# A change to a kernel

A Trainium2 kernel in raw Bass. Each change is traced through the code before it is run; then its result is given, and at the end why.

## The inputs

From the reference program:

~~~python
kernel_name = 'mk_vit_tower_d1_tok_img1024_r4_0c5a11'
~~~

The reference program's inputs, by name, type and shape:

~~~text
x: float32 [16, 3, 96, 96]
L0_tok_weight: float32 [256, 768]
L0_tok_class_token: float32 [1, 1, 256]
L0_tok_pos_embedding: float32 [1, 1, 256]
L0_attn_Wqkv: float32 [256, 768]
L0_attn_Wout: float32 [256, 256]
L0_attn_bout: float32 [256]
L0_ffn_w_q: float32 [256, 512]
L0_ffn_w_k: float32 [256, 512]
L0_ffn_w_gate: float32 [256, 64]
L0_ffn_value_experts: float32 [8, 8, 256, 64]
L0_ffn_output_experts: float32 [8, 8, 64, 256]
~~~

## The kernel

This version passes the check below. Parts that the changes do not touch are left out, as marked.

~~~python
from contextlib import ExitStack
import numpy as np
import concourse.bass as bass
from concourse import mybir
from concourse.alu_op_type import AluOpType as ALU
ACT = mybir.ActivationFunctionType
AX = mybir.AxisListType.X
F32 = mybir.dt.float32
F32R = mybir.dt.float32r
BF16 = mybir.dt.bfloat16
U8 = mybir.dt.uint8
P = 128
B, CH, IMG, PATCH = 16, 3, 96, 16
SIDE = IMG // PATCH
NPATCH = SIDE * SIDE
S = NPATCH + 1
D = 256
KC = D // P
DIN = PATCH * PATCH * CH
DC = DIN // P
T = B * S
GI = 3
G = -(-B // GI)
R = GI * S
RL = -(-R // 16) * 16
TP = G * R
NT = -(-T // P)
HALF = T // 2
NH1, DH1 = 16, 16
PAIRS = NH1 // 2
JP = 4
RT = 2
JS = JP // RT
BI = 4
NB = B // BI
UN = KC * BI
NH2, DH2, NE = 8, 64, 8
C2 = NH2 // 2
OEU = 4
NOU = C2 * NE // OEU
MEU = 2
NMU = C2 * NE // MEU
NMR = 4
TI = [range(t * P // S, (min((t + 1) * P, T) - 1) // S + 1) for t in range(NT)]
TI_MAX = max(len(i) for i in TI)
TROWS = [min(P, T - t * P) for t in range(NT)]
ROUND = 12582912.0
Q_EPS = 1e-5
BIG = 3.0e38
_C = {}
_w = 0
for _n, _k in (("ident", 128), ("cos", S), ("sin", S), ("par", 4 + JS), ("keep", S), ("cbias", S),
               ("blk2", 32), ("blk", NT * TI_MAX), ("rank", NE), ("rowsel", 2 * R), ("hsel", NH2)):
    _C[_n] = (_w, _w + _k)
    _w += _k
NCONST = _w
def shape_constants():
    c = np.zeros((P, NCONST), np.float32)
    def put(name, a):
        c[:a.shape[0], _C[name][0]:_C[name][0] + a.shape[1]] = a
    r = np.arange(P)
    put("ident", np.eye(P, dtype=np.float32))
    i = ((r % DH1) // 2).astype(np.float32)
    theta = np.power(np.float32(10000.0), np.float32(-2.0) * (i - np.float32(1.0)) / np.float32(DH1))
    ang = (np.arange(S, dtype=np.float32)[None, :] * theta[:, None].astype(np.float32)).astype(np.float32)
    put("cos", np.cos(ang))
    put("sin", np.sin(ang) * np.where(r % 2 == 0, -1.0, 1.0)[:, None].astype(np.float32))
    scale2 = DH2 ** -0.5
    put("par", np.stack([(r // DH1) % 2 == 0, (r // DH1) % 2 == 1, (r < DH2) * scale2, (r >= DH2) * scale2]
                    + [r // 32 % JS == j for j in range(JS)], 1))
    r2, k2 = np.arange(2 * S), np.arange(S)
    put("keep", ((r2 % S)[:, None] <= k2[None, :]).astype(np.float32))
    put("cbias", np.where(k2[None, :] > (r2 % S)[:, None], -BIG, 0.0).astype(np.float32))
    put("blk2", ((r2 // S)[:, None] == np.arange(32)[None, :] // DH1).astype(np.float32))
    put("blk", np.concatenate([(t * P + r)[:, None] // S == t * P // S + np.arange(TI_MAX)[None, :]
                               for t in range(NT)], 1).astype(np.float32))
    put("rank", np.tile(np.arange(NE, 0, -1, dtype=np.float32), (P, 1)))
    rows = np.zeros((3, 2 * R), np.float32)
    rows[0, :R] = 1.0
    rows[1, :R] = np.arange(R) % S == 0
    rows[2, R:] = 1.0
    put("rowsel", rows)
    put("hsel", (np.arange(NH2 * NE)[:, None] // NE == np.arange(NH2)[None, :]).astype(np.float32))
    return c
def bcast(ap, axis, n):
    v = ap.unsqueeze(axis)
    shape = list(v.shape)
    shape[axis] = n
    return v.to_broadcast(shape)
def vit_block(nc, x, tokw, vecs, consts, wqkv, wout, w2, ve, oe, mask_rows, out):
    with ExitStack() as ctx:
        def sem(name):
            return ctx.enter_context(nc.semaphore(name))
        def sbuf(stack, name, shape, dt=F32, side="left"):
            return stack.enter_context(nc.sbuf_tensor(name, shape, dt, side=side))
# ... lines 96 to 105 left out
        NVR = 2
# ... lines 107 to 109 left out
        stat6 = sbuf(ctx, "stat6", [R, 2, 6])
        mv = sbuf(ctx, "mv", [R, 2, G, 2])
        lnv = sbuf(ctx, "lnv", [R, 2, G])
        rstd = sbuf(ctx, "rstd", [R, 2, G])
        xhat = sbuf(ctx, "xhat", [R, 2, D])
        first = ExitStack()
        proj = ExitStack()
        wqhi = sbuf(proj, "wqhi", [P, 5, KC, D], F32R, "right")
        wqlo = sbuf(proj, "wqlo", [P, 5, KC, D], F32R, "right")
        x1hi = sbuf(proj, "x1hi", [P, KC, TP], F32R, "right")
        x1lo = sbuf(proj, "x1lo", [P, KC, TP], F32R, "right")
        x1hi2 = sbuf(proj, "x1hi2", [P, KC, B, 2, S], F32R, "right")
        x1lo2 = sbuf(proj, "x1lo2", [P, KC, B, 2, S], F32R, "right")
        wo = sbuf(first, "wo", [P, KC, D])
        biasb = sbuf(first, "biasb", [R, 2, D])
        tok = ExitStack()
        xp = sbuf(tok, "xp", [RL, G, DIN])
        sqjunk = sbuf(tok, "sqjunk", [R, 2, DIN])
        NQB = 3
        qb = sbuf(tok, "qb", [R, NQB, DIN], BF16)
        qT = sbuf(tok, "qT", [P, 2, DC, R + 1], BF16)
        tw = sbuf(tok, "tw", [P, DC * D])
        tern = sbuf(tok, "tern", [P, DC * D], BF16)
        vrow = sbuf(tok, "vrow", [3, D])
        wqraw = sbuf(tok, "wqraw", [P, 5, KC, D])
        w2raw = sbuf(tok, "w2raw", [P, KC, W2C])
        small = sbuf(tok, "small", [P, 8])
        amax = sbuf(tok, "amax", [R, G])
        ssq = sbuf(tok, "ssq", [R, G])
        msq = sbuf(tok, "msq", [R, G])
        rrms = sbuf(tok, "rrms", [R, G])
# ... lines 141 to 145 left out
        tok.close()
        ropet = sbuf(first, "ropet", [P, 2, HALF])
        ropex = sbuf(first, "ropex", [P, 2, HALF])
        qun = sbuf(first, "qun", [P, KC, B, JS, S])
        kun = sbuf(first, "kun", [P, KC, B, 2, S])
        qrot = sbuf(first, "qrot", [P, KC, B, JS, S])
        krot = sbuf(first, "krot", [P, KC, B, 2, S])
        vblk = sbuf(first, "vblk", [2 * S, B, PAIRS, 2, DH1])
        proj.close()
        soft = ExitStack()
        en = sbuf(soft, "en", [2 * S, 2, 2, RT, KC, 2, JS, S], F32, "right")
        ed = sbuf(soft, "ed", [2 * S, RT, KC, BI, JS, S], F32, "right")
        rden = sbuf(soft, "rden", [P, UN * S], F32, "right")
# ... lines 159 to 186 left out
        q2 = sbuf(qk, "q2", [P, C2, B, 2, S])
        k2 = sbuf(qk, "k2", [P, C2, T])
        qk.close()
        NOR, NOE = 4, 2
        def oe_units(name, n, dt):
            return [sbuf(last, f"{name}{u}", [P, OEU, D], dt) for u in n]
# ... lines 193 to 198 left out
        RAW = [0] + [(u - 1) % 2 for u in range(1, NOU)]
        w2s.close()
        NGR = 3
        ot = sbuf(last, "ot", [P, T], F32, "right")
        oT = sbuf(last, "oT", [P, 2, 2, T], F32R, "right")
        gx = sbuf(last, "gx", [P, NGR, 2, 2, HALF], F32R, "right")
        ps = ctx.enter_context(nc.psum_tensor("ps", [P, 8, 512], F32))
        x_in = [sem(f"x_in{g}") for g in range(G)]
        tokw_in, const_in, vec_in, wqkv_in, w2_in, wout_in = (
            sem(n) for n in ("tokw_in", "const_in", "vec_in", "wqkv_in", "w2_in", "wout_in"))
        ve_in = [sem(f"ve_in{e}") for e in range(NVR)]
        oe_in = [sem(f"oe_in{e}") for e in range(NOR)]
        mask_out = sem("mask_out")
        mask_in = [sem(f"mask_in{w}") for w in range(NMR)]
        out_done = sem("out_done")
        names = """pool_setup ident_ready bias_ps bias_sb wabs tot_ps wscale clip_t tern_pre tern_ready sq_done msq_ready rrms_ready
            qpar amaxed yround_ready qb_ready qT_ps qT_sb proj_ps h0_ready lnv_ready rstd_ready xhat_ready x1T_ps x1hi_ready
            x1lo_ready x1_twice wqhi_ready wqlo_ready w2hi_ready w2lo_ready act_read rope_t proj1_ps qT2_sb
            s_ps exp_ready en_ready pv_ps den_ps rden_ready yT_ready yT_pad op_ps h0b_ready h1_ready x2T_ps x2hi_ready
            x2lo_ready qk2_ps qk2_ready gate_ps ez_ready gchain gm_ready gmT_ps gmThi_ready gmTlo_ready maskT_ready gateb_ps gateb_ready
            s2_ps sc_ready sub_ready e2_ready schain rs_ready p2_ready pt_ps pv0_ps g0_ready pv2_ps ot_ready glo_ready ptb_ready vehi_ready velo_ready ve_ps sel0_ready sel_ready
            v2_ready oT_hi oThi_ready oTlo_ready g_ready main_ps oehi_ready oelo_ready acc_done out_ready qchain lnchain""".split()
        sm = {n: sem(n) for n in names}
        def cols(name, rows=P):
            a, b = _C[name]
            return cst[0:rows, a:b]
        def images(g):
            return min(GI, B - g * GI)
        def split3(pe, o, lhi, llo, rhi, rlo, start, stop):
            pe.matmul(o, llo, rhi, start=start, stop=False)
            pe.matmul(o, lhi, rlo, start=False, stop=False)
            return pe.matmul(o, lhi, rhi, start=False, stop=stop)
        NV = B // 2
        def qk_set(hf, c):
            return [("qk", hf, c, kind) for kind in range(4)]
        PJ = qk_set(0, 0) + qk_set(0, 1) + [("v", m, 0, 0) for m in range(NV // 2)] + qk_set(1, 0)
        PJ += [("v", m, 0, 0) for m in range(NV // 2, NV)] + qk_set(1, 1)
        NPJ, NEARLY = len(PJ), KC * 4
        PJB = [6, 7, 4, 5] + [0, 1, 2, 3] + [4, 5, 6, 7] + [0, 1, 2, 3] + [4, 5, 6, 7] + [4, 5, 6, 7]
        PJPREV = [max([m for m in range(n) if PJB[m] == PJB[n]], default=-1) for n in range(NPJ)]
        QSTEPS = 5
        def act_reads(n):
            return len([j for j in PJ[:n + 1] if j[0] == "v" or j[3] % 2 == 0])
        def rope_reads(n):
            return QSTEPS * len([j for j in PJ[:n - PJ[n][3] % 2] if j[0] == "qk" and j[3] % 2 == 0]) + 2
        QK2 = [(hf, c, kind) for hf in range(2) for c in range(C2) for kind in "kq"]
        PV_AT = 1
        PVB = [4 + 2 * ((c - 1) % 2) for c in range(C2)]
        NOP = (NB - 1) * BI * S // R
        OPB = [(4 + g // 2, g % 2 * D) if g < NOP else (1, (g - NOP) * D) for g in range(G)]
        D_ORDER = [("turn", 0), ("turn", 1), ("turn", 2), ("gate", 0), ("qk", 0), ("out", 4), ("out", 5),
# ... lines 250 to 253 left out
        GATES = [range(t, min(t + 2, NT)) for t in range(0, NT, 2)]
        LAST = (NE - 1) * NT
        JOBS = [(e, t, 0, NH2) for e in range(NE - 1) for t in range(NT)]
        JOBS += [(NE - 1, t, k, k + NH2 // 2) for k in (0, NH2 // 2) for t in range(NT)]
        NJ = len(JOBS)
        JBANK = [4 + n % 4 for n in range(NJ)]
        JPREV = [max([m for m in range(n) if JBANK[m] == JBANK[n]], default=-1) for n in range(NJ)]
        OE_EARLY = [NT * (NVR + 1) + 3, NT * (NVR + 2) + 3, LAST - 1]
        SOFT = [NT - 1 + NT * g for g in range(G)]
        LAG_MAX, LAG_SUM, LAG_TURN = 1, 4, 8
        TILE_G = [TI[t][-1] // GI for t in range(NT)]
        def soft_at(n, lag):
            return [g for g in range(G) if SOFT[g] + lag == n]
        def turn_at(n):
            return [t for t in range(NT) if SOFT[TILE_G[t]] + LAG_TURN == n]
        def groups_of(t):
            return -(-min((t + 1) * P, T) // R)
        block = ctx.enter_context(nc.Block())
        @block.sync
        def _(sp):
# ... lines 274 to 286 left out
            def ve_load(e):
                sp.wait_ge(sm["vehi_ready"], e - NVR + 1)
                sp.wait_ge(sm["velo_ready"], e - NVR + 1)
                sp.dma_start(veraw[:, e % NVR], ve[e]).then_inc(ve_in[e % NVR], 16)
            def oe_load(u):
                before = [v for v in range(u) if RAW[v] == RAW[u]]
                if before:
                    sp.wait_ge(sm["oehi_ready"], before[-1] + 1)
                    sp.wait_ge(sm["oelo_ready"], before[-1] + 1)
                sp.dma_start(oeraw[RAW[u]][:], oe[u]).then_inc(oe_in[u % NOR], 16)
            def mask_load(w):
                if w >= NMR:
                    sp.wait_ge(sm["glo_ready"], MEU * (w - NMR + 1))
                c, e = w * MEU // NE, w * MEU % NE
                for p_ in range(2):
                    r0 = (2 * c + p_) * NE + e
                    sp.dma_start(maskb[p_ * DH2:(p_ + 1) * DH2, w % NMR],
                                 bcast(mask_rows[r0:r0 + MEU], 0, DH2)).then_inc(mask_in[w % NMR], 16)
            ve_load(NVR)
            sp.wait_ge(sm["maskT_ready"], NT)
# ... lines 307 to 331 left out
        def _(pool):
# ... lines 333 to 335 left out
            def qkv_lo(b):
                pool.wait_ge(sm["wqhi_ready"], b + 1)
                pool.tensor_tensor(wqlo[:, b], wqraw[:, b], wqhi[:, b].bitcast(F32),
                                   ALU.subtract).then_inc(sm["wqlo_ready"], 1)
# ... lines 340 to 343 left out
            def w2_lo(n):
                pool.wait_ge(sm["w2hi_ready"], n + 1)
                part = slice(n % 2 * W2C // 2, (n % 2 + 1) * W2C // 2)
                pool.tensor_tensor(w2lo[:, n // 2, part], w2raw[:, n // 2, part], w2hi[:, n // 2, part].bitcast(F32),
                                   ALU.subtract).then_inc(sm["w2lo_ready"], 1)
# ... lines 349 to 356 left out
            for g in range(G):
                pool.wait_ge(sm["xhat_ready"], g + 1)
                pool.tensor_tensor(h[:, g], h[:, g], biasb[:, 1], ALU.add).then_inc(sm["h0b_ready"], 1)
            def ve_lo(e):
                if e >= NVR:
                    pool.wait_ge(sm["ve_ps"], NT * (e - NVR + 1))
                pool.wait_ge(sm["vehi_ready"], e + 1)
                pool.tensor_tensor(velo[:, e % NVR], veraw[:, e % NVR], vehi[:, e % NVR].bitcast(F32),
                                   ALU.subtract).then_inc(sm["velo_ready"], 1)
            for e in range(NVR):
                ve_lo(e)
            pool.wait_ge(const_in, 16)
            pool.tensor_copy(gate_sel[:], bcast(cols("hsel", NH2 * NE), 2, DH2)).then_inc(sm["pool_setup"], 1)
            for g in range(G):
                pool.wait_ge(sm["lnv_ready"], G + g + 1)
                pool.tensor_tensor(rstd[:, 1, g:g + 1], lnv[:, 1, g:g + 1], half_neg[0:R, 0:1],
                                   ALU.pow).then_inc(sm["rstd_ready"], 1)
            def less_max(g):
                k, n = g % 2, C2 * images(g)
                pool.wait_ge(sm["sc_ready"], g + 1)
                pool.tensor_tensor(sc[:, k, 0:n], sc[:, k, 0:n], bcast(mx2[:, k, 0:n], 2, S),
                                   ALU.subtract).then_inc(sm["sub_ready"], 1)
            def probabilities(g):
                k, ni = g % 2, images(g)
                n = C2 * ni
                pool.wait_ge(sm["rs_ready"], g + 1)
                pool.tensor_tensor(prob[:, :, g * R:g * R + ni * S].rearrange("p c (i s) -> p c i s", s=S),
                                   pe2[:, k, 0:n].rearrange("p (c i) s -> p c i s", c=C2),
                                   bcast(rs2[:, k, 0:n].rearrange("p (c i) -> p c i", c=C2), 3, S),
                                   ALU.mult).then_inc(sm["p2_ready"], 1)
            def oe_lo(u):
                pool.wait_ge(sm["oehi_ready"], u + 1)
                pool.tensor_tensor(oelo[u % NOR][:], oeraw[RAW[u]][:], oehi[u % NOR][:].bitcast(F32),
                                   ALU.subtract).then_inc(sm["oelo_ready"], 1)
            for n in range(NJ):
# ... lines 392 to 399 left out
                if n >= LAST:
# ... lines 401 to 403 left out
                    pool.tensor_tensor(v2[0:m, t, hs], v2[0:m, t, hs], bcast(gtop[0:m, t, hs], 2, DH2),
                                       ALU.mult).then_inc(sm["v2_ready"], 1)
        @block.scalar
        def _(act):
            def square(g):
                act.wait_ge(x_in[g], 16)
                if g >= 2:
                    act.wait_ge(sm["sq_done"], g - 1)
                act.activation(sqjunk[:, g % 2], xp[0:R, g], ACT.Square,
                               accum_out=ssq[:, g:g + 1]).then_inc(sm["sq_done"], 1)
            def round_up(g):
                act.wait_ge(sm["qpar"], g // GI + 1)
                act.activation(xp[0:R, g], xp[0:R, g], ACT.Copy, bias=ROUND,
                               scale=qsc[:, g:g + 1]).then_inc(sm["yround_ready"], 1)
            def quantised_T(g):
                act.wait_ge(sm["qT_ps"], g + 1)
                act.wait_ge(sm["proj_ps"], g - 1)
                src = ps[:, g % 2, :].bitcast(BF16)[:, 0:DC * (R + 1)].rearrange("p (c t) -> p c t", c=DC)
                act.activation(qT[:, g % 2, :, 0:R], src[:, :, 0:R], ACT.Copy).then_inc(sm["qT2_sb"], 1)
            def x1_hi(g):
                act.wait_ge(sm["x1T_ps"], g + 1)
                act.activation(x1hi[:, :, g * R:(g + 1) * R],
                               ps[:, 4 + g % 2, 0:KC * R].rearrange("p (c t) -> p c t", c=KC),
                               ACT.Copy).then_inc(sm["x1hi_ready"], 1)
            def wq_hi(b):
                act.wait_ge(wqkv_in, 16)
                act.activation(wqhi[:, b], wqraw[:, b], ACT.Copy).then_inc(sm["wqhi_ready"], 1)
            def w2_hi(n):
                part = slice(n % 2 * W2C // 2, (n % 2 + 1) * W2C // 2)
                act.wait_ge(w2_in, 16)
                act.activation(w2hi[:, n // 2, part], w2raw[:, n // 2, part], ACT.Copy).then_inc(sm["w2hi_ready"], 1)
# ... lines 435 to 486 left out
            def x1_pairs(hf):
                tc, im = slice(hf * HALF, (hf + 1) * HALF), slice(hf * B // 2, (hf + 1) * B // 2)
                for once, twice in ((x1hi, x1hi2), (x1lo, x1lo2)):
                    src = once[:, :, tc].bitcast(F32).rearrange("p c (i s) -> p c i s", s=S)
                    for p_ in range(2):
                        act.activation(twice[:, :, im, p_], src, ACT.Copy).then_inc(sm["x1_twice"], 1)
            def exps(b, kind):
                if kind == 0 and b >= 2:
                    act.wait_ge(sm["pv_ps"], b - 1)
                if kind == 1 and b >= 1:
                    act.wait_ge(sm["den_ps"], b)
                for t in range(2):
                    act.wait_ge(sm["s_ps"], 4 * b + 2 * kind + t + 1)
                    src = ps[0:2 * S, 2 * t:2 * t + 2, 0:KC * 2 * JS * S]
                    if kind == 0:
                        dst = en[:, b % 2, t].rearrange("p r c i j s -> p r (c i j s)")
                    else:
                        src = src.rearrange("p r (c x) -> p r c x", c=KC)
                        dst = ed[:, :, :, 2 * t:2 * t + 2].rearrange("p r c i j s -> p r c (i j s)")
                    act.activation(dst, src, ACT.Exp, scale=DH1 ** -0.5).then_inc(sm["exp_ready"], 1)
            for n in range(NPJ):
                proj_read(n)
# ... lines 509 to 512 left out
            def ve_hi(e):
                act.wait_ge(ve_in[e % NVR], 16 * (e // NVR + 1))
                if e >= NVR:
                    act.wait_ge(sm["ve_ps"], NT * (e - NVR + 1))
                act.activation(vehi[:, e % NVR], veraw[:, e % NVR], ACT.Copy).then_inc(sm["vehi_ready"], 1)
# ... lines 518 to 522 left out
            def x2_hi(g):
                act.wait_ge(sm["x2T_ps"], g + 1)
                src = ps[:, 2 + g % 2, 0:2 * KC * R].rearrange("p (a c t) -> p a c t", a=2, c=KC)
                act.activation(h1T[:, :, g * R:(g + 1) * R], src[:, 1], ACT.Copy)
                act.activation(x2hi[:, :, g * R:(g + 1) * R], src[:, 0], ACT.Copy).then_inc(sm["x2hi_ready"], 1)
            def exp_gate(t):
                act.wait_ge(sm["gate_ps"], t + 1)
                act.activation(ez[0:TROWS[t], t], ps[0:TROWS[t], t % 2, 0:NH2 * NE], ACT.Exp,
                               scale=-1.0).then_inc(sm["ez_ready"], 1)
            def qk2_evac(n):
                hf, c, kind = QK2[n]
                act.wait_ge(sm["qk2_ps"], n + 1)
                src, col = ps[:, 4 + n % 4, 0:HALF], slice(hf * HALF, (hf + 1) * HALF)
                if kind == "k":
                    act.activation(k2[:, c, col], src, ACT.Copy).then_inc(sm["qk2_ready"], 1)
                else:
                    for p_ in range(2):
                        ins = act.activation(q2[:, c, 8 * hf:8 * hf + 8, p_], src.rearrange("p (i s) -> p i s", s=S),
                                             ACT.Copy, scale=cols("par")[:, 2 + p_:3 + p_])
                    ins.then_inc(sm["qk2_ready"], 1)
# ... lines 543 to 549 left out
            def first_expert(g):
                act.wait_ge(sm["ve_ps"], g + 1)
                act.activation(v2[0:TROWS[g], g].rearrange("p a b -> p (a b)"), ps[0:TROWS[g], 4 + g % 4, :],
                               ACT.Copy).then_inc(sm["sel0_ready"], 1)
            def exp2(g):
                act.wait_ge(sm["sub_ready"], g + 1)
                if g >= 2:
                    act.wait_ge(sm["p2_ready"], g - 1)
                n = C2 * images(g)
                act.activation(pe2[:, g % 2, 0:n], sc[:, g % 2, 0:n], ACT.Exp).then_inc(sm["e2_ready"], 1)
            def gmT_evac(g):
                act.wait_ge(sm["gmT_ps"], g + 1)
                act.activation(gmThi[:, g * P:g * P + TROWS[g]], ps[0:NH2 * NE, g % 2, 0:TROWS[g]],
                               ACT.Copy).then_inc(sm["gmThi_ready"], 1)
            def spread_p(t):
                m = TROWS[t]
                act.wait_ge(sm["pt_ps"], t + 1)
                src = ps[0:m, t % 2, 0:NH2 * S].rearrange("p (h s) -> p h s", h=NH2)
                for j in range(len(TI[t])):
                    ins = act.activation(ptb[0:m, t, :, j], src, ACT.Copy,
                                         scale=cols("blk", m)[:, t * TI_MAX + j:t * TI_MAX + j + 1])
                ins.then_inc(sm["ptb_ready"], 1)
            def oe_hi(u):
                act.wait_ge(oe_in[u % NOR], 16 * (u // NOR + 1))
                if u >= NOR:
                    act.wait_ge(sm["main_ps"], OEU * (u - NOR + 1))
                act.activation(oehi[u % NOR][:], oeraw[RAW[u]][:], ACT.Copy).then_inc(sm["oehi_ready"], 1)
# ... lines 577 to 594 left out
            def oT_hi(c):
                act.wait_ge(sm["ot_ready"], c)
                if c >= 2:
                    act.wait_ge(sm["glo_ready"], (c - 1) * NE)
                act.activation(oT[:, c % 2, 0], ot[:], ACT.Copy).then_inc(sm["oThi_ready"], 1)
# ... lines 600 to 604 left out
        def _(dve):
            count = {}
            def step(name, ins):
                count[name] = count.get(name, 0) + 1
                ins.then_inc(sm[name], 1)
                dve.wait_ge(sm[name], count[name])
            def absmax(g):
                dve.wait_ge(x_in[g], 16)
                dve.tensor_reduce(amax[:, g:g + 1], xp[0:R, g], AX, ALU.max,
                                  apply_absolute_value=True).then_inc(sm["amaxed"], 1)
            def mean_square(b):
                dve.wait_ge(sm["sq_done"], GI * (b + 1))
                s_ = slice(GI * b, GI * b + GI)
                dve.tensor_scalar(msq[:, s_], ssq[:, s_], 1.0 / DIN, 1e-6, ALU.mult,
                                  ALU.add).then_inc(sm["msq_ready"], 1)
            def quant_scales(b):
                dve.wait_ge(sm["rrms_ready"], b + 1)
                s_ = slice(GI * b, GI * b + GI)
                step("qchain", dve.tensor_tensor(amn[:, s_], amax[:, s_], rrms[:, s_], ALU.mult))
                step("qchain", dve.tensor_scalar(amc[:, s_], amn[:, s_], Q_EPS, None, ALU.max))
                step("qchain", dve.reciprocal(iam[:, s_], amc[:, s_]))
                dve.scalar_tensor_tensor(out=qsc[:, s_], in0=rrms[:, s_], scalar=127.0, in1=iam[:, s_],
                                         op0=ALU.mult, op1=ALU.mult).then_inc(sm["qpar"], 1)
                step("qchain", dve.tensor_scalar(dqs[:, s_], amc[:, s_], small[0:R, 3:4], None, ALU.mult))
            for g in range(GI):
                absmax(g)
                if g == 0:
                    dve.wait_ge(tokw_in, 16)
                    dve.tensor_reduce(small[:, 0:1], tw[:], AX, ALU.add,
                                      apply_absolute_value=True).then_inc(sm["wabs"], 1)
            dve.wait_ge(const_in, 16)
            dve.tensor_copy(ident_bf[:], cols("ident")).then_inc(sm["ident_ready"], 1)
            dve.wait_ge(sm["amaxed"], GI)
            mean_square(0)
# ... lines 639 to 645 left out
            def quantised(g):
                dve.wait_ge(sm["yround_ready"], g + 1)
                if g >= NQB:
                    dve.wait_ge(sm["qT_ps"], g - NQB + 1)
                dve.tensor_scalar(qb[:, g % NQB], xp[0:R, g], ROUND, 127.0, ALU.subtract,
                                  ALU.min).then_inc(sm["qb_ready"], 1)
            def quantised_T(g):
                dve.wait_ge(sm["qT_ps"], g + 1)
                src = ps[:, g % 2, :].bitcast(BF16)[:, 0:DC * (R + 1)].rearrange("p (c t) -> p c t", c=DC)
                dve.tensor_copy(qT[:, g % 2, :, 0:R], src[:, :, 0:R]).then_inc(sm["qT_sb"], 1)
            def ln_stats(which, g):
                step("lnchain", dve.bn_stats(stat6[:, which], h[:, g]))
                step("lnchain", dve.bn_aggr(mv[:, which, g], stat6[:, which]))
                dve.tensor_scalar(lnv[:, which, g:g + 1], mv[:, which, g, 1:2], 1e-5, None,
                                  ALU.add).then_inc(sm["lnv_ready"], 1)
            def ln_apply(which, g):
                n = which * G + g
                dve.wait_ge(sm["rstd_ready"], n + 1)
                if g >= 2:
                    dve.wait_ge(sm["x2T_ps" if which else "x1T_ps"], g - 1)
                dve.tensor_scalar(xhat[:, g % 2], h[:, g], mv[:, which, g, 0:1], rstd[:, which, g:g + 1],
                                  ALU.subtract, ALU.mult).then_inc(sm["xhat_ready"], 1)
            def embed(g):
                dve.wait_ge(sm["proj_ps"], g + 1)
                if g == 0:
                    dve.wait_ge(sm["bias_sb"], 1)
                step("h0_ready", dve.scalar_tensor_tensor(
                    out=h[:, g], in0=ps[0:R, 2 + g % 2, 0:D], scalar=dqs[:, g:g + 1], in1=biasb[:, 0],
                    op0=ALU.mult, op1=ALU.add))
                ln_stats(0, g)
            def x1_lo(g):
                dve.wait_ge(sm["x1hi_ready"], g + 1)
                tc = slice(g * R, (g + 1) * R)
                dve.tensor_tensor(x1lo[:, :, tc], ps[:, 4 + g % 2, 0:KC * R].rearrange("p (c t) -> p c t", c=KC),
                                  x1hi[:, :, tc].bitcast(F32), ALU.subtract).then_inc(sm["x1lo_ready"], 1)
# ... lines 681 to 712 left out
            def rope(hf, c, kinds=(0, 2)):
                im = slice(hf * B // 2, (hf + 1) * B // 2)
                def by_image(a):
                    return a.rearrange("p (i s) -> p i s", s=S)
                def many(ins):
                    ins.then_inc(sm["rope_t"], 1)
                    count["rope_t"] = count.get("rope_t", 0) + 1
                cos, sin = bcast(cols("cos"), 1, B // 2), bcast(cols("sin"), 1, B // 2)
                for kind in kinds:
                    n, w = PJ.index(("qk", hf, c, kind)), kind // 2
                    own, other = (by_image(ps[:, PJB[m], 0:HALF]) for m in (n, n + 1))
                    tmp, part = by_image(ropet[:, w]), by_image(ropex[:, w])
                    dve.wait_ge(sm["proj1_ps"], n + 2)
                    many(dve.tensor_tensor(part, other, sin, ALU.mult))
                    dve.wait_ge(sm["act_read"], act_reads(n))
                    step("rope_t", dve.tensor_tensor(tmp, own, cos, ALU.mult))
                    step("rope_t", dve.tensor_tensor(tmp, tmp, part, ALU.add))
                    dst, par = (krot, 0) if kind else (qrot, 4)
                    for j in range(2):
                        many(dve.tensor_scalar(dst[:, c, im, j], tmp, cols("par")[:, par + j:par + j + 1], None, ALU.mult))
            def causal(b):
                for t in range(2):
                    dve.wait_ge(sm["exp_ready"], 4 * b + t + 1)
                    v = en[:, b % 2, t].rearrange("p r c i j s -> p (r c i j) s")
                    dve.tensor_tensor(v, v, bcast(cols("keep", 2 * S), 1, 2 * KC * JP),
                                      ALU.mult).then_inc(sm["en_ready"], 1)
            rope(0, 0)
            rope(0, 1)
            rope(1, 0)
            rope(1, 1, (0,))
            causal(0)
            rope(1, 1, (2,))
            dve.wait_ge(sm["proj1_ps"], NPJ)
            dve.memset(yT[:, :, T:TP], 0.0).then_inc(sm["yT_pad"], 1)
            def denominators(b):
                if b:
                    dve.wait_ge(sm["yT_ready"], b)
                dve.wait_ge(sm["den_ps"], b + 1)
                dve.reciprocal(rden[:], ps[:, 5 + 2 * (b % 2), 0:UN * S]).then_inc(sm["rden_ready"], 1)
            def normalise(b):
                dve.wait_ge(sm["rden_ready"], b + 1)
                dve.wait_ge(sm["pv_ps"], b + 1)
                dve.tensor_tensor(yT[:, :, b * BI * S:(b + 1) * BI * S],
                                  ps[:, 4 + 2 * (b % 2), 0:UN * S].rearrange("p (c t) -> p c t", c=KC),
                                  rden[:].rearrange("p (c t) -> p c t", c=KC), ALU.mult).then_inc(sm["yT_ready"], 1)
            for b in range(1, NB - 1):
                causal(b)
                denominators(b - 1)
                normalise(b - 1)
            denominators(NB - 2)
            normalise(NB - 2)
            causal(NB - 1)
            def residual(g):
                dve.wait_ge(sm["op_ps"], g // 2 * 2 + 2)
                dve.wait_ge(sm["h0b_ready"], g + 1)
                step("h1_ready", dve.tensor_tensor(
                    h[:, g], h[:, g], ps[0:R, OPB[g][0], OPB[g][1]:OPB[g][1] + D], ALU.add))
                ln_stats(1, g)
            def x2_lo(g):
                dve.wait_ge(sm["x2hi_ready"], g + 1)
                tc = slice(g * R, (g + 1) * R)
                dve.tensor_tensor(x2lo[:, :, tc], ps[:, 2 + g % 2, 0:KC * R].rearrange("p (c t) -> p c t", c=KC),
                                  x2hi[:, :, tc].bitcast(F32), ALU.subtract).then_inc(sm["x2lo_ready"], 1)
            residual(0)
            residual(1)
            ln_apply(1, 0)
            residual(2)
# ... lines 780 to 783 left out
            x2_lo(2)
            denominators(NB - 1)
            normalise(NB - 1)
            residual(3)
            ln_apply(1, 3)
# ... lines 789 to 795 left out
            def gates(tiles):
                m, n, w = TROWS[tiles[0]], len(tiles), slice(tiles[0], tiles[-1] + 1)
                dve.wait_ge(sm["ez_ready"], tiles[-1] + 1)
                def heads(a):
                    return a.rearrange("p t h e -> p (t h) e")
# ... lines 801 to 808 left out
                step("gchain", dve.tensor_tensor(hot, eq, bcast(first, 2, NE), ALU.is_equal))
                dve.tensor_tensor(heads(gm[0:m, w]), hot, gt, ALU.mult).then_inc(sm["gm_ready"], 1)
            def row_max(g):
                k, n = g % 2, C2 * images(g)
                dve.wait_ge(sm["s2_ps"], g + 1)
                if g >= 2:
                    dve.wait_ge(sm["e2_ready"], g - 1)
                src = ps[0:2 * S, 2 + g % 2, 0:n * S].rearrange("p (u s) -> p u s", s=S)
                step("schain", dve.tensor_tensor(sc[:, k, 0:n], src, bcast(cols("cbias", 2 * S), 1, n), ALU.add))
                dve.tensor_reduce(mx2[:, k, 0:n], sc[:, k, 0:n], AX, ALU.max).then_inc(sm["sc_ready"], 1)
            def row_sum(g):
                k, n = g % 2, C2 * images(g)
                dve.wait_ge(sm["e2_ready"], g + 1)
                if g >= 2:
                    dve.wait_ge(sm["p2_ready"], g - 1)
                step("schain", dve.tensor_reduce(sm2[:, k, 0:n], pe2[:, k, 0:n], AX, ALU.add))
                dve.reciprocal(rs2[:, k, 0:n], sm2[:, k, 0:n]).then_inc(sm["rs_ready"], 1)
            def gate_halves(t):
                dve.wait_ge(sm["gmThi_ready"], t + 1)
                tc, m = slice(t * P, t * P + TROWS[t]), TROWS[t]
                dve.tensor_tensor(gmTlo[:, tc], ps[0:NH2 * NE, t % 2, 0:m], gmThi[:, tc].bitcast(F32),
                                  ALU.subtract).then_inc(sm["gmTlo_ready"], 1)
                dve.tensor_scalar(maskT[:, tc], gmThi[:, tc].bitcast(F32), 0.0, None,
                                  ALU.is_gt).then_inc(sm["maskT_ready"], 1)
            def select(n):
                e, t, h0, h1 = JOBS[n]
                dve.wait_ge(sm["ve_ps"], n + 1)
                if e == 1:
                    dve.wait_ge(sm["sel0_ready"], t + 1)
                else:
                    dve.wait_ge(sm["sel_ready"], n - 2 * NT + 1)
                m = TROWS[t]
                dve.copy_predicated(v2[0:m, t, h0:h1], bcast(onehot[0:m, t, h0:h1, e], 2, DH2),
                                    ps[0:m, JBANK[n], 0:(h1 - h0) * DH2].rearrange("p (a b) -> p a b", b=DH2)).then_inc(
                    sm["sel_ready"], 1)
            def first_chunk(hf):
# ... lines 845 to 851 left out
                dve.tensor_tensor(gx[:, 0, 0, hf], maskb[:, 0, 0, col], oT[:, 0, 0, col].bitcast(F32),
                                  ALU.mult).then_inc(sm["g_ready"], 1)
                step("oT_hi", dve.tensor_tensor(oT[:, 0, 1, col], ot[:, col], oT[:, 0, 0, col].bitcast(F32), ALU.subtract))
                dve.tensor_tensor(gx[:, 0, 1, hf], maskb[:, 0, 0, col], oT[:, 0, 1, col].bitcast(F32),
                                  ALU.mult).then_inc(sm["glo_ready" if hf else "g0_ready"], 1)
            for tiles in GATES:
                gates(tiles)
# ... lines 859 to 868 left out
            def oe_lo(u):
                dve.wait_ge(sm["oehi_ready"], u + 1)
                if u >= NOR:
                    dve.wait_ge(sm["main_ps"], OEU * (u - NOR + 1))
                dve.tensor_tensor(oelo[u % NOR][:], oeraw[RAW[u]][:], oehi[u % NOR][:].bitcast(F32),
                                  ALU.subtract).then_inc(sm["oelo_ready"], 1)
            def by_half(a):
                return a.rearrange("p (a t) -> p a t", a=2)
            for k in range(1, C2 * NE):
                c, w = k // NE, k // MEU
                if k % NE == PV_AT + 3 and c + 1 < C2:
                    o = PVB[c + 1]
                    dve.wait_ge(sm["pv2_ps"], c + 1)
                    dve.tensor_tensor(by_half(ot[:]), ps[:, o:o + 2, 0:HALF], by_half(gateb[:, c + 1]),
                                      ALU.mult).then_inc(sm["ot_ready"], 1)
                if k % NE == PV_AT + 5 and c + 1 < C2:
                    dve.wait_ge(sm["oThi_ready"], c + 1)
# ... lines 886 to 895 left out
                dve.tensor_tensor(gx[:, k % NGR].rearrange("p a b t -> p a (b t)"),
                                  bcast(maskb[:, w % NMR, k % MEU], 1, 2), oT[:, c % 2].bitcast(F32),
                                  ALU.mult).then_inc(sm["glo_ready"], 1)
            for m in range(KC):
                for hf in range(2):
# ... lines 901 to 904 left out
        def _(pe):
# ... lines 906 to 912 left out
            pe.wait_ge(sm["wabs"], 1)
            pe.matmul(ps[:, 6, 0:1], ones[:], small[:, 0:1], start=True, stop=True).then_inc(sm["tot_ps"], 1)
            def qT_there(g):
                if g < 2:
                    pe.wait_ge(sm["qT_sb"], g + 1)
                else:
                    pe.wait_ge(sm["qT2_sb"], g - 1)
            def turn_q(g):
                pe.wait_ge(sm["qb_ready"], g + 1)
                if g == 0:
                    pe.wait_ge(sm["ident_ready"], 1)
                if g >= 2:
                    qT_there(g - 2)
                dst = ps[:, g % 2, :].bitcast(BF16)
                for c in range(DC):
                    ins = pe.transpose(dst[:, c * (R + 1):c * (R + 1) + R], qb[:, g % NQB, c * P:(c + 1) * P],
                                       ident_bf[0:R, 0:R])
                ins.then_inc(sm["qT_ps"], 1)
            def embed(g):
                qT_there(g)
                if g == 0:
                    pe.wait_ge(sm["tern_ready"], 1)
                if g >= 2:
                    pe.wait_ge(sm["h0_ready"], g - 1)
                for c in range(DC):
                    ins = pe.matmul(ps[0:R, 2 + g % 2, 0:D], qT[:, g % 2, c, 0:R], tern[:, c * D:(c + 1) * D],
                                    start=(c == 0), stop=(c == DC - 1))
                ins.then_inc(sm["proj_ps"], 1)
            def turn_x(g):
                pe.wait_ge(sm["xhat_ready"], g + 1)
                if g >= 2:
                    pe.wait_ge(sm["x1lo_ready"], g - 1)
                for c in range(KC):
                    ins = pe.transpose(ps[:, 4 + g % 2, c * R:(c + 1) * R], xhat[:, g % 2, c * P:(c + 1) * P],
                                       cst[0:R, 0:R])
                ins.then_inc(sm["x1T_ps"], 1)
            WB = (0, 2, 1, 3)
            def bank_free(m):
                if PJ[m][0] == "v" or PJ[m][3] % 2 == 0:
                    pe.wait_ge(sm["act_read"], act_reads(m))
                if PJ[m][0] == "qk":
                    pe.wait_ge(sm["rope_t"], rope_reads(m))
            def proj_job(n):
# ... lines 956 to 973 left out
                else:
                    pe.wait_ge(sm["x1_twice"], 4 * (2 * a * 2 // B + 1))
                    for ii in range(2):
                        for k in range(KC):
                            xh, xl = (x[:, k, 2 * a + ii].rearrange("p a s -> p (a s)") for x in (x1hi2, x1lo2))
                            ins = split3(pe, ps[0:2 * S, PJB[n], ii * D:(ii + 1) * D], xh, xl,
                                         wqhi[:, 4, k], wqlo[:, 4, k], k == 0, k == KC - 1)
                ins.then_inc(sm["proj1_ps"], 1)
# ... lines 982 to 987 left out
                    proj_job(0)
                if 0 <= s_ - 4 < G:
                    turn_x(s_ - 4)
                if s_ >= G + 2:
                    proj_job(s_ - G - 1)
            for n in range(3, NPJ):
                proj_job(n)
            def scores(b, kind):
                late = b * BI * 2 // B + 1
                pe.wait_ge(sm["rope_t"], 2 * QSTEPS * KC * late)
                pe.wait_ge(sm["act_read"], act_reads(PJ.index(("qk", late - 1, KC - 1, 2))))
                if b == kind == 0:
                    for n in range(NPJ):
                        if PJB[n] < 4 and n not in PJPREV:
                            bank_free(n)
                for t in range(2):
                    if b + kind:
                        pe.wait_ge(sm["exp_ready"], 4 * b + 2 * kind + t - 1)
                    for ii in range(2):
                        i = b * BI + 2 * t + ii
                        for c in range(KC):
                            o = (c * 2 + ii) * JS * S
                            for r in range(RT):
                                rows = slice(r * P // RT, (r + 1) * P // RT)
                                key = (kun if kind else krot)[rows, c, i].rearrange("p a b -> p (a b)")
                                qry = (qun if kind else qrot)[rows, c, i].rearrange("p a b -> p (a b)")
                                ins = pe.matmul(ps[0:2 * S, 2 * t + r, o:o + JS * S], key, qry, start=True, stop=True)
                    ins.then_inc(sm["s_ps"], 1)
            def attend(b):
                if b < 2:
                    pe.wait_ge(sm["act_read"], act_reads(NPJ - 1))
                    pe.wait_ge(sm["rope_t"], rope_reads(NPJ - 1))
                if b >= 2:
                    pe.wait_ge(sm["yT_ready"], b - 1)
                for ii in range(BI):
                    if ii % 2 == 0:
                        pe.wait_ge(sm["en_ready"], 2 * b + ii // 2 + 1)
                    if b == NB - 1 and ii == 2:
                        turn_x2(0)
                    for c in range(KC):
                        u = c * BI + ii
                        for j in range(JP):
                            vv = vblk[:, b * BI + ii, c * JP + j].rearrange("p a b -> p (a b)")
                            ins = pe.matmul(ps[32 * j:32 * j + 32, 4 + 2 * (b % 2), u * S:(u + 1) * S], vv,
                                            en[:, b % 2, ii // 2, j // JS, c, ii % 2, j % JS], start=True, stop=True)
                ins.then_inc(sm["pv_ps"], 1)
            def denominators(b):
                pe.wait_ge(sm["exp_ready"], 4 * b + 4)
                if b < 2:
                    pe.wait_ge(sm["act_read"], act_reads(NPJ - 1))
                    pe.wait_ge(sm["rope_t"], rope_reads(NPJ - 1))
                if b >= 2:
                    pe.wait_ge(sm["yT_ready"], b - 1)
                for j in range(JP):
                    ins = pe.matmul(ps[32 * j:32 * j + 32, 5 + 2 * (b % 2), 0:UN * S], cols("blk2", 2 * S),
                                    ed[:, j // JS, :, :, j % JS], start=True, stop=True)
                ins.then_inc(sm["den_ps"], 1)
            def out_proj(g):
                if g < NOP:
                    pe.wait_ge(wout_in, 16)
                    pe.wait_ge(sm["yT_ready"], NB - 1)
                else:
                    pe.wait_ge(sm["yT_pad"], 1)
                    pe.wait_ge(sm["yT_ready"], NB)
                o, w = OPB[g]
                for k in range(KC):
                    ins = pe.matmul(ps[0:R, o, w:w + D], yT[:, k, g * R:(g + 1) * R], wo[:, k],
                                    start=(k == 0), stop=(k == KC - 1))
                ins.then_inc(sm["op_ps"], 1)
            def turn_x2(g):
                pe.wait_ge(sm["xhat_ready"], G + g + 1)
                if g >= 2:
                    pe.wait_ge(sm["x2lo_ready"], g - 1)
                else:
                    pe.wait_ge(sm["exp_ready"], 4 * NB)
                for a in range(2):
                    for c in range(KC):
                        src = (h[:, g] if a else xhat[:, g % 2])[:, c * P:(c + 1) * P]
                        o = (a * KC + c) * R
                        ins = pe.transpose(ps[:, 2 + g % 2, o:o + R], src, cst[0:R, 0:R])
                ins.then_inc(sm["x2T_ps"], 1)
            for b in range(NB):
                scores(b, 0)
# ... lines 1071 to 1080 left out
            NQ = NH2 * DH2
            def gate_job(t):
                if t == 1:
                    pe.wait_ge(sm["h1_ready"], G)
                elif t >= 2:
                    pe.wait_ge(sm["ez_ready"], t - 1)
                pe.wait_ge(sm["x2lo_ready"], groups_of(t))
                tc = slice(t * P, t * P + TROWS[t])
                for k in range(KC):
                    ins = split3(pe, ps[0:TROWS[t], t % 2, 0:NH2 * NE], x2hi[:, k, tc], x2lo[:, k, tc],
                                 w2hi[:, k, 2 * NQ:], w2lo[:, k, 2 * NQ:], k == 0, k == KC - 1)
                ins.then_inc(sm["gate_ps"], 1)
            def qk2_job(n):
                hf, c, kind = QK2[n]
                if n == 0:
                    pe.wait_ge(sm["h1_ready"], 2)
                elif n == 1:
                    pe.wait_ge(sm["h1_ready"], NOP)
                elif n < 4:
                    pe.wait_ge(sm["yT_ready"], NB)
                else:
                    pe.wait_ge(sm["qk2_ready"], n - 3)
# ... lines 1103 to 1136 left out
            def turn_gates(t):
                pe.wait_ge(sm["gm_ready"], t // 2 + 1)
                if t < 2:
                    pe.wait_ge(sm["ez_ready"], NT)
                else:
                    pe.wait_ge(sm["gmTlo_ready"], t - 1)
                m = TROWS[t]
                pe.transpose(ps[0:NH2 * NE, t % 2, 0:m], gm[0:m, t].rearrange("p a b -> p (a b)"),
                             cst[0:m, 0:m]).then_inc(sm["gmT_ps"], 1)
            def gate_rows(n):
                c, hf = n // 2, n % 2
                if n < 2:
                    pe.wait_ge(sm["gmTlo_ready"], NT)
                    pe.wait_ge(sm["pool_setup"], 3)
                else:
                    pe.wait_ge(sm["gateb_ready"], n - 1)
                rows, col = gate_sel[:, 2 * c:2 * c + 2].rearrange("p a b -> p (a b)"), slice(hf * HALF, (hf + 1) * HALF)
                pe.matmul(ps[:, hf, 0:HALF], rows, gmTlo[:, col], start=True, stop=False)
                pe.matmul(ps[:, hf, 0:HALF], rows, gmThi[:, col], start=False, stop=True).then_inc(sm["gateb_ps"], 1)
            def scores2(g):
                if g < 2:
# ... lines 1158 to 1170 left out
            def turn_p(t):
                pe.wait_ge(sm["p2_ready"], TILE_G[t] + 1)
                if t < 2:
                    pe.wait_ge(sm["gateb_ready"], 2 * C2)
                else:
                    pe.wait_ge(sm["ptb_ready"], t - 1)
                m = TROWS[t]
                for c in range(C2):
                    ins = pe.transpose(ps[0:m, t % 2, c * 2 * S:(c + 1) * 2 * S], prob[:, c, t * P:t * P + m],
                                       cst[0:2 * S, 0:2 * S])
                ins.then_inc(sm["pt_ps"], 1)
# ... lines 1182 to 1197 left out
            def pair_attention(c):
                o = PVB[c]
                if c < 3:
                    pe.wait_ge(sm["sel_ready"], max(m for m in range(NJ) if JBANK[m] in (o, o + 1)) - NT + 1)
                else:
                    pe.wait_ge(sm["ot_ready"], c - 2)
                pe.wait_ge(sm["v2_ready"], NT if c < C2 // 2 else 2 * NT)
                for t in range(NT):
                    ins = attend2(c, t, o)
                ins.then_inc(sm["pv2_ps"], 1)
            def product(k, m, hf):
                u = k // OEU
                col = slice(m * P, (m + 1) * P)
                return split3(pe, ps[:, 2 * m + hf, 0:HALF], oehi[u % NOR][:, k % OEU, col], oelo[u % NOR][:, k % OEU, col],
                              gx[:, k % NGR, 0, hf], gx[:, k % NGR, 1, hf], k == 0, k == C2 * NE - 1)
            def first_product(hf):
                def operands(m):
                    return ps[:, 2 * m + hf, 0:HALF], slice(m * P, (m + 1) * P)
# ... lines 1216 to 1265 left out
def kernel(**inputs):
# ... lines 1267 to 1270 left out
    rows = np.zeros((G * GI, S, DIN), np.float32)
    rows[:B, 1:] = patches
    rows = np.concatenate([rows.reshape(G, R, DIN), np.zeros((G, RL - R, DIN), np.float32)], 1)
# ... lines 1274 to 1292 left out
    args = [nc.dram_tensor(n, a.shape, F32, kind="ExternalInput").ap() for n, a in arrays.items()]
    out = nc.dram_tensor("out", [KC, P, 2, HALF], F32, kind="ExternalOutput").ap()
    mask_rows = nc.dram_tensor("mask_rows", [NH2 * NE, T], mybir.dt.bfloat16, kind="Internal").ap()
# ... lines 1296 to 1300 left out
~~~

## The check

Each version is built for the chip and then run in the instruction-level simulator with its race detector on. The run must end, and the outputs must be finite and agree with the reference within bounds. A version can fail by a data race, a semaphore race, a deadlock, NaN or inf, wrong values, a read of memory that it has not written, or a refusal by the build. The simulator fills memory that was never written with NaN and refuses most reads of bytes that still belong to an earlier tile. The race detector takes semaphore waits and drains, with what follows from them, as order. Queue order serves between TensorE's matmuls and transposes, except in the row-tile case below; on another engine it does not order a compute instruction's write after an earlier compute instruction's read, whatever the distance. It also counts as data races, when nothing orders them, two engines on one PSUM bank and 32-partition quadrant, reads included; two matmuls from different row tiles of one tiling mode into one bank and quadrant; and two Pool instructions in which different Q7 cores both read or both write the same 16 partitions, the cores being counted from each operand's start partition. A wait on an engine's compute instruction covers its earlier compute instructions. Most reads of SBUF or PSUM bytes last written under another tensor's name are refused, padding included.

## Change 1, to the kernel above

~~~diff
--- before.py
+++ after.py
@@ -49,7 +49,7 @@
 BIG = 3.0e38
 _C = {}
 _w = 0
-for _n, _k in (("ident", 128), ("cos", S), ("sin", S), ("par", 4 + JS), ("keep", S), ("cbias", S),
+for _n, _k in (("ident", 128), ("cos", S), ("sin", S), ("par", 4 + JS), ("ahead", S), ("cbias", S),
                ("blk2", 32), ("blk", NT * TI_MAX), ("rank", NE), ("rowsel", 2 * R), ("hsel", NH2)):
     _C[_n] = (_w, _w + _k)
     _w += _k
@@ -69,7 +69,7 @@
     put("par", np.stack([(r // DH1) % 2 == 0, (r // DH1) % 2 == 1, (r < DH2) * scale2, (r >= DH2) * scale2]
                     + [r // 32 % JS == j for j in range(JS)], 1))
     r2, k2 = np.arange(2 * S), np.arange(S)
-    put("keep", ((r2 % S)[:, None] <= k2[None, :]).astype(np.float32))
+    put("ahead", np.where((r % (P // RT))[:, None] > k2[None, :], -BIG, 0.0).astype(np.float32))
     put("cbias", np.where(k2[None, :] > (r2 % S)[:, None], -BIG, 0.0).astype(np.float32))
     put("blk2", ((r2 // S)[:, None] == np.arange(32)[None, :] // DH1).astype(np.float32))
     put("blk", np.concatenate([(t * P + r)[:, None] // S == t * P // S + np.arange(TI_MAX)[None, :]
@@ -122,6 +122,8 @@
         x1lo2 = sbuf(proj, "x1lo2", [P, KC, B, 2, S], F32R, "right")
         wo = sbuf(first, "wo", [P, KC, D])
         biasb = sbuf(first, "biasb", [R, 2, D])
+        keys_bf = sbuf(first, "keys_bf", [P, 2, S], BF16)
+        ahead_bf = sbuf(first, "ahead_bf", [P, 2 * KC * JS, S], BF16)
         tok = ExitStack()
         xp = sbuf(tok, "xp", [RL, G, DIN])
         sqjunk = sbuf(tok, "sqjunk", [R, 2, DIN])
@@ -214,7 +216,7 @@
         names = """pool_setup ident_ready bias_ps bias_sb wabs tot_ps wscale clip_t tern_pre tern_ready sq_done msq_ready rrms_ready
             qpar amaxed yround_ready qb_ready qT_ps qT_sb proj_ps h0_ready lnv_ready rstd_ready xhat_ready x1T_ps x1hi_ready
             x1lo_ready x1_twice wqhi_ready wqlo_ready w2hi_ready w2lo_ready act_read rope_t proj1_ps qT2_sb
-            s_ps exp_ready en_ready pv_ps den_ps rden_ready yT_ready yT_pad op_ps h0b_ready h1_ready x2T_ps x2hi_ready
+            s_ps exp_ready ahead_ready pv_ps den_ps rden_ready yT_ready yT_pad op_ps h0b_ready h1_ready x2T_ps x2hi_ready
             x2lo_ready qk2_ps qk2_ready gate_ps ez_ready gchain gm_ready gmT_ps gmThi_ready gmTlo_ready maskT_ready gateb_ps gateb_ready
             s2_ps sc_ready sub_ready e2_ready schain rs_ready p2_ready pt_ps pv0_ps g0_ready pv2_ps ot_ready glo_ready ptb_ready vehi_ready velo_ready ve_ps sel0_ready sel_ready
             v2_ready oT_hi oThi_ready oTlo_ready g_ready main_ps oehi_ready oelo_ready acc_done out_ready qchain lnchain""".split()
@@ -730,17 +732,16 @@
                     dst, par = (krot, 0) if kind else (qrot, 4)
                     for j in range(2):
                         many(dve.tensor_scalar(dst[:, c, im, j], tmp, cols("par")[:, par + j:par + j + 1], None, ALU.mult))
-            def causal(b):
-                for t in range(2):
-                    dve.wait_ge(sm["exp_ready"], 4 * b + t + 1)
-                    v = en[:, b % 2, t].rearrange("p r c i j s -> p (r c i j) s")
-                    dve.tensor_tensor(v, v, bcast(cols("keep", 2 * S), 1, 2 * KC * JP),
-                                      ALU.mult).then_inc(sm["en_ready"], 1)
+            def ahead():
+                for r in range(RT):
+                    rows = slice(r * P // RT, r * P // RT + S)
+                    dve.tensor_copy(keys_bf[rows], bcast(cols("ident")[rows, rows], 1, 2)).then_inc(sm["ahead_ready"], 1)
+                    dve.tensor_copy(ahead_bf[rows], bcast(cols("ahead")[rows], 1, 2 * KC * JS)).then_inc(sm["ahead_ready"], 1)
             rope(0, 0)
+            ahead()
             rope(0, 1)
             rope(1, 0)
             rope(1, 1, (0,))
-            causal(0)
             rope(1, 1, (2,))
             dve.wait_ge(sm["proj1_ps"], NPJ)
             dve.memset(yT[:, :, T:TP], 0.0).then_inc(sm["yT_pad"], 1)
@@ -756,12 +757,10 @@
                                   ps[:, 4 + 2 * (b % 2), 0:UN * S].rearrange("p (c t) -> p c t", c=KC),
                                   rden[:].rearrange("p (c t) -> p c t", c=KC), ALU.mult).then_inc(sm["yT_ready"], 1)
             for b in range(1, NB - 1):
-                causal(b)
                 denominators(b - 1)
                 normalise(b - 1)
             denominators(NB - 2)
             normalise(NB - 2)
-            causal(NB - 1)
             def residual(g):
                 dve.wait_ge(sm["op_ps"], g // 2 * 2 + 2)
                 dve.wait_ge(sm["h0b_ready"], g + 1)
@@ -1000,9 +999,15 @@
                     for n in range(NPJ):
                         if PJB[n] < 4 and n not in PJPREV:
                             bank_free(n)
+                    pe.wait_ge(sm["ahead_ready"], 2 * RT)
                 for t in range(2):
                     if b + kind:
                         pe.wait_ge(sm["exp_ready"], 4 * b + 2 * kind + t - 1)
+                    if kind == 0:
+                        for r in range(RT):
+                            rows = slice(r * P // RT, r * P // RT + S)
+                            pe.matmul(ps[0:2 * S, 2 * t + r, 0:2 * KC * JS * S], keys_bf[rows].rearrange("p a s -> p (a s)"),
+                                      ahead_bf[rows].rearrange("p u s -> p (u s)"), start=True, stop=False)
                     for ii in range(2):
                         i = b * BI + 2 * t + ii
                         for c in range(KC):
@@ -1011,7 +1016,8 @@
                                 rows = slice(r * P // RT, (r + 1) * P // RT)
                                 key = (kun if kind else krot)[rows, c, i].rearrange("p a b -> p (a b)")
                                 qry = (qun if kind else qrot)[rows, c, i].rearrange("p a b -> p (a b)")
-                                ins = pe.matmul(ps[0:2 * S, 2 * t + r, o:o + JS * S], key, qry, start=True, stop=True)
+                                ins = pe.matmul(ps[0:2 * S, 2 * t + r, o:o + JS * S], key, qry, start=kind == 1,
+                                                stop=kind == 1 or (ii, c) == (1, KC - 1))
                     ins.then_inc(sm["s_ps"], 1)
             def attend(b):
                 if b < 2:
@@ -1021,7 +1027,7 @@
                     pe.wait_ge(sm["yT_ready"], b - 1)
                 for ii in range(BI):
                     if ii % 2 == 0:
-                        pe.wait_ge(sm["en_ready"], 2 * b + ii // 2 + 1)
+                        pe.wait_ge(sm["exp_ready"], 4 * b + ii // 2 + 1)
                     if b == NB - 1 and ii == 2:
                         turn_x2(0)
                     for c in range(KC):
~~~

### Trace

1. The hunks, in order.
 - Constant table: slot "keep" becomes "ahead", same width S = 37.
 - Its contents: 0/1 over 74 rows become -BIG/0 over 128 rows, by r % 64.
 - New SBUF tiles `keys_bf` [128, 2, 37] and `ahead_bf` [128, 8, 37], BF16, in `first`, after `biasb` and before `tok`.
 - Semaphore `en_ready` is replaced by `ahead_ready`.
 - DVE: `causal` goes and `ahead` arrives, called after `rope(0, 0)`.
 - DVE: the calls `causal(0)`, `causal(b)` and `causal(NB - 1)` go.
 - PE `scores`: a wait for `ahead_ready` 4, a mask matmul per t and r into bank 2t + r, and `start=kind == 1` on the score matmuls.
 - PE `attend`: waits on `exp_ready` where it waited on `en_ready`.

2. Is the mask the same function? The old one kept key ≤ query, with key = partition % 37 and query = column. The new one puts -BIG where `(r % (P // RT)) > k2`. Rows read are 0..36 for r = 0 and 64..100 for r = 1; r % 64 gives 0..36 for both. `cols("ident")[rows, rows]` for r = 1 takes rows 64..100 and columns 64..100, again a 37 × 37 identity, copied twice along the free axis. With lhsT [37, 74] and rhs [37, 296], output[a·37 + s, n] = ahead[s, n % 37]. The orientation agrees with `keep`.

3. Do the columns line up? Score blocks start at o = (c·2 + ii)·74: 0, 148 for ii = 0 (c = 0, 1), and 74, 222 for ii = 1. Each is 74 wide, so together they cover 0..295. The mask covers `0:2 * KC * JS * S` = 0..295, each run of 37 being one query sequence. `exps` reads `0:KC * 2 * JS * S` = 296. No column is left out, and 296 fp32 fit one bank.

4. Numbers. -3.0e38 in BF16 stays finite, below about 3.39e38, and the products are one -3e38 plus zeros. Adding an ordinary score leaves about -3e38. `exps` uses scale 16^-0.5 = 0.25, so the argument is about -7.5e37, and exp of it is 0; the Trainium skill gives exp(-Inf) as 0 and, per sign, exponents at or above the high threshold as a saturation cubic. Masked entries of `en` become 0, as the product with `keep` made them. Kind 1 (`ed`) had no mask before and has none now.

5. Do the written bits hold? The Trainium skill's PSUM page says a first matmul with the start flag clears the whole bank over the quadrants written, and a matmul without it adds where the bit is set. For b = 0, t = 0, r = 0: the mask matmul starts bank 0 on partitions 0..73, setting bits in columns 0..295. The four score matmuls have start False and add, each to its own 74 columns. No second start falls in the bank before `exps` reads. In kind 1 every score matmul has start True, over single-matmul blocks, so cleared bits do no harm. The next kind 0 begins with a fresh mask start. The stop flag falls at (ii, c) = (1, 1) for each r; the same page says that flag has no observable effect. Accumulation is sound for b = 0, 1 and 3 alike.

6. Row tiles. Could mask and score matmuls be different row tiles in one bank? The mask reads 37 rows from 0 or 64; more than 32 and at most 64, so it takes the 64-row tile at that start. The scores read 64 rows from the same start. Stationary width is 74 in both. Bank 2t + r is reached only by row tile r, so `ps[0:2 * S, 2 * t + r, ...]` closes it.

7. Is the bank free when the mask lands? At b = kind = 0 the `bank_free` loop runs first, and the `ahead_ready` wait follows. For b = 1, t = 0 the wait is 4 + 0 + 0 - 1 = 3: the exps of b = 0, kind 1, t = 0. For b = 3, t = 1 it is 12. The mask matmul sits after `pe.wait_ge(sm["exp_ready"], 4 * b + 2 * kind + t - 1)`, so the last reader is done.

8. Who writes the new operands? `ahead` makes four `tensor_copy` calls, each incrementing once, and PE waits for `2 * RT` = 4. DVE reads `cst`, for which it waited on `const_in` earlier. Written rows are 0..36 and 64..100, exactly those read. Shapes [37, 2, 37] and [37, 8, 37] match on both sides, starts 0 and 64 are quadrant starts, and both matmul operands are BF16. `rope_t` counts are untouched, since `ahead` uses its own semaphore. `ahead` waits on nothing and precedes only DVE work, so no cycle arises.

9. The removed block's waits. `attend` must see `en` after ACT: for b, t it waits `4 * b + ii // 2 + 1`. At b = 0: 1 and 2. At b = 3: 13 and 14. These are the kind-0 exps of that t. Refill: `exps` waits `pv_ps` b - 1 for b ≥ 2, so en[0] at b = 2 waits for attend(0). `en` is now written by ACT alone, and that wait also reaches back to the older writes.

10. Did `causal` order anything else? On DVE it brought `exp_ready`. The `yT` memset has its own `proj1_ps` NPJ wait. `denominators` waits `den_ps`, which on PE follows `exp_ready` 4b + 4; `normalise` waits `pv_ps`; `residual` waits `op_ps` and `h0b_ready`. On PE, `en_ready` had implied DVE progress; `attend` and `denominators` hold explicit `act_read`, `rope_t` and `yT_ready` waits, and `out_proj` holds `yT_pad`. `turn_x2(0)` waits `exp_ready` 16 before touching bank 2. Nothing printed leant on the removed block alone.

11. Space and overlay. Growth is 148 + 592 = 740 bytes per partition; the total cannot be formed because allocations are left out. `tok` and the `ropet` group both start after the new tiles, so they shift together and their mutual overlay is unchanged. Tiles placed after `first` closes now lie differently over its old bytes; those lines are left out. `keys_bf` is last read in scores(3, 0), ahead of `out_proj`'s reads of neighbouring `wo`, which lessens the concern without settling it.

12. Weighing: no printed line fails. The riskiest new access is the accumulation of scores on the mask matmul in banks 0..3; the whole-width start of step 5 and the `exp_ready` wait of step 7 close it. The residual doubt is the shifted overlay after `first`. The forecast is that the version passes.

Verdict before the run: it passes the check (chance of passing: 80 in 100).

### Result

The version passed the check. It also gave the right result on a Trainium2 chip.

## Why change 1 passed

A near version failed with a data race:

~~~text
PsumBankConflict: PSUM bank conflict (core 0): PE WRITE(ps) and the earlier PE WRITE(ps) both use PSUM bank 1, partitions 0-31, and nothing orders them: the earlier instruction is PE instruction #281 and engine PE is only synchronized with PE instructions through #255. PSUM collision: two Tensor Engine matmuls from different row tiles (stationary operands at SBUF partitions 0 and 64, tiling mode 64x128) write the same PSUM bank quadrant (partitions 0-73 and 0-73) without ordering. The PE array runs different row tiles of one tiling mode concurrently; on trn2 this is NRT error 1004 (PSUM_COLLISION) at 4 or more fp32 columns per matmul and silently wrong sums at 1-2 columns.
[cut]
~~~

From that version to this one (the hunks that bear on the fault; 2 others are left out):

~~~diff
--- before.py
+++ after.py
@@ -70,5 +70,5 @@
                     + [r // 32 % JS == j for j in range(JS)], 1))
     r2, k2 = np.arange(2 * S), np.arange(S)
-    put("ahead", np.where(k2[:, None] > k2[None, :], -BIG, 0.0).astype(np.float32))
+    put("ahead", np.where((r % (P // RT))[:, None] > k2[None, :], -BIG, 0.0).astype(np.float32))
     put("cbias", np.where(k2[None, :] > (r2 % S)[:, None], -BIG, 0.0).astype(np.float32))
     put("blk2", ((r2 // S)[:, None] == np.arange(32)[None, :] // DH1).astype(np.float32))
@@ -123,6 +123,6 @@
         wo = sbuf(first, "wo", [P, KC, D])
         biasb = sbuf(first, "biasb", [R, 2, D])
-        keys_bf = sbuf(first, "keys_bf", [S, 2, S], BF16)
-        ahead_bf = sbuf(first, "ahead_bf", [S, 2 * KC * JS, S], BF16)
+        keys_bf = sbuf(first, "keys_bf", [P, 2, S], BF16)
+        ahead_bf = sbuf(first, "ahead_bf", [P, 2 * KC * JS, S], BF16)
         tok = ExitStack()
         xp = sbuf(tok, "xp", [RL, G, DIN])
@@ -734,6 +734,8 @@
                         many(dve.tensor_scalar(dst[:, c, im, j], tmp, cols("par")[:, par + j:par + j + 1], None, ALU.mult))
             def ahead():
-                dve.tensor_copy(keys_bf[:], bcast(cols("ident", S)[:, 0:S], 1, 2)).then_inc(sm["ahead_ready"], 1)
-                dve.tensor_copy(ahead_bf[:], bcast(cols("ahead", S), 1, 2 * KC * JS)).then_inc(sm["ahead_ready"], 1)
+                for r in range(RT):
+                    rows = slice(r * P // RT, r * P // RT + S)
+                    dve.tensor_copy(keys_bf[rows], bcast(cols("ident")[rows, rows], 1, 2)).then_inc(sm["ahead_ready"], 1)
+                    dve.tensor_copy(ahead_bf[rows], bcast(cols("ahead")[rows], 1, 2 * KC * JS)).then_inc(sm["ahead_ready"], 1)
             rope(0, 0)
             ahead()
@@ -1004,6 +1006,7 @@
                     if kind == 0:
                         for r in range(RT):
-                            pe.matmul(ps[0:2 * S, 2 * t + r, 0:2 * KC * JS * S], keys_bf[:].rearrange("p a s -> p (a s)"),
-                                      ahead_bf[:].rearrange("p u s -> p (u s)"), start=True, stop=False)
+                            rows = slice(r * P // RT, r * P // RT + S)
+                            pe.matmul(ps[0:2 * S, 2 * t + r, 0:2 * KC * JS * S], keys_bf[rows].rearrange("p a s -> p (a s)"),
+                                      ahead_bf[rows].rearrange("p u s -> p (u s)"), start=True, stop=False)
                     for ii in range(2):
                         i = b * BI + 2 * t + ii
~~~

The likeliest break was the row tile of the new mask matmul. In `scores` it writes bank `2 * t + r`, and the kind-0 score matmuls then add into that bank from operand rows `r * P // RT`, which start at partition 0 or 64.

In this version `keys_bf[rows]` and `ahead_bf[rows]` start at the same `r * P // RT`. Their 37 rows lie in the same 64-row tile as the scores, so queue order between the two matmuls is enough.

The near version used `keys_bf[:]` and `ahead_bf[:]`, tiles of S rows at partition 0, for both r. For r = 1 the mask came from partition 0 and the scores from 64. The message names exactly that: bank 1, stationary operands at 0 and 64, mode 64x128. It does not name source lines; the pair is likely the t = 0, r = 1 mask and its first score matmul.

The message states the rule that decides the case, and the Trainium skill's PSUM page agrees: different row tiles may not write one bank at the same time, and software must order them.

The operand copies at rows 64 to 100 and the table's `r % (P // RT)` supply the second tile's data. Adding is sound because the mask starts the bank once over columns 0 to 295.

The trace in hindsight. The forecast was right. Step 6 decided it, with step 5 for accumulation and step 9 for the moved waits.

Step 6 is false as worded: bank 2t + r is "reached only by row tile r". Inside `scores` that holds, but `out_proj` also writes bank 1 and `turn_x2` banks 2 and 3, from operands taller than 64 rows.

Step 8 is false in "waits on nothing and precedes only DVE work": `ahead` queues behind `rope(0, 0)`, which waits for `proj1_ps` and `act_read`, and PE's `scores` waits for `ahead_ready`. There is still no cycle, since PE issues every `proj_job` before the scores.

Step 11's overlay doubt rested on left-out lines; the passing check settles it for the simulator, and the correct chip result agrees.

To carry over. When a matmul is added to seed a PSUM bank that row-tiled matmuls then accumulate into, check that its stationary operand starts at the same row-tile partition as theirs, for every r.
